# A change to a kernel

A Trainium2 kernel in raw Bass. Each change is traced through the code before it is run; then its result is given, and at the end why.

## The inputs

From the reference program:

~~~python
kernel_name = 'mk_adj_resnorm_d2_adj_r2_864c64'
~~~

The reference program's inputs, by name, type and shape:

~~~text
x: float32 [16, 512, 128]
adj: float32 [16, 512, 512]
L1_gnn_w_se: float32 [3, 128]
L1_gnn_b_se: float32 [3]
L1_gnn_conv1_w: float32 [128, 128, 1]
L1_gnn_bn1_g: float32 [128]
L1_gnn_bn1_b: float32 [128]
L1_gnn_bn1_m: float32 [128]
L1_gnn_bn1_v: float32 [128]
L1_gnn_conv2_w: float32 [128, 128, 17]
L1_gnn_bn2_g: float32 [128]
L1_gnn_bn2_b: float32 [128]
L1_gnn_bn2_m: float32 [128]
L1_gnn_bn2_v: float32 [128]
L1_gnn_w_msg: float32 [128, 128]
L1_gnn_b_msg: float32 [128]
L1_gnn_w_ih: float32 [384, 256]
L1_gnn_b_ih: float32 [384]
L1_gnn_w_hh: float32 [384, 128]
L1_gnn_b_hh: float32 [384]
~~~

## The kernel

This version passes the check below. Parts that the changes do not touch are left out, as marked.

~~~python
from contextlib import ExitStack
import numpy as np
import concourse.bass as bass
from concourse import mybir
F32 = mybir.dt.float32
F32R = mybir.dt.float32r
ALU = mybir.AluOpType
ACT = mybir.ActivationFunctionType
AX = mybir.AxisListType
B, N, D = 16, 512, 128
T = N // 128
SE = 3
TAPS = 17
PAD = TAPS // 2
HT = (TAPS + 1) // 2
HALF = N // 2
HW = HALF + PAD
EPS = 1e-5
MIN_NORM = 1e-15
MAX_NORM = 1.0 - 0.004
ARTANH_MAX = float(np.float32(1 - 1e-07))
SERIES_BELOW = 0.25
SERIES = [1.0 / (2 * k + 1) for k in range(8)]
(V_G1, V_B1, V_M1, V_V1, V_G2, V_B2, V_M2, V_V2, V_IR, V_IZ, V_IN, V_HR, V_HZ, V_HN, V_SE) = range(15)
N_VEC = 15
(C_MU, C_NU, C_AA, C_BA, C_CA, C_AB, C_BB, C_CB) = range(8)
(W_SC1, W_BI1, W_SC2, W_BI2, W_HR, W_HZ, W_N, W_HHN, W_NU, W_T1, W_T2, W_T3, W_T4) = range(13)
# ... lines 28 to 42 left out
def build(nc, x, adj_t, w_conv2, w_gru, w_small, vectors, b_msg, rows_const, ident_in, out):
    with ExitStack() as ctx:
        def sem(name):
            return ctx.enter_context(nc.semaphore(name))
        def sb(name, shape, dt=F32, where=ctx):
            return where.enter_context(nc.sbuf_tensor(name, shape, dt))
        def psum(name):
            return ctx.enter_context(nc.psum_tensor(name, [128, 512], F32))
# ... lines 51 to 53 left out
        bank_x = psum("bank_x")
# ... lines 55 to 57 left out
        adj_sb = [sb(f"adj_sb{i}", [128, T, N]) for i in range(2)]
# ... lines 59 to 69 left out
        der = sb("der", [128, 13])
# ... lines 71 to 85 left out
        y1 = sb("y1", [128, T, 128])
        st1 = sb("st1", [128, T, 6])
        mv1 = sb("mv1", [128, 3, T])
        ve1 = sb("ve1", [128, T])
        rstd1 = sb("rstd1", [128, T])
        x1_rows = [sb(f"x1_rows{i}", [128, T, 128]) for i in range(2)]
# ... lines 92 to 94 left out
        h = sb("h", [128, 3, HW])
        h_hi = sb("h_hi", [128, 3, HW], F32R)
        h_lo = sb("h_lo", [128, 3, HW], F32R)
        x1_bias = sb("x1_bias", [128, N])
        sm = [sb(f"sm{i}", [128, B * T]) for i in range(8)]
        pow_half = sb("pow_half", [128, B * T])
        nbias2 = sb("nbias2", [128, T])
        prep = ExitStack()
        EARLY = 2
        CHUNKS = [(2, 6), (6, 11), (11, B)]
        x_all = [sb(f"x_all{c}", [128, (b1 - b0) * T, 128], where=prep) for c, (b0, b1) in enumerate(CHUNKS)]
        x_sq = [sb(f"x_sq{i}", [128, T, 128], where=prep) for i in range(EARLY)]
        w2_st = sb("w2_st", [128, TAPS, 128], where=prep)
# ... lines 108 to 119 left out
        q_hi = sb("q_hi", [128, N], F32R)
# ... lines 121 to 137 left out
        y2 = sb("y2", [128, T, 128])
        st2 = sb("st2", [128, T, 6])
        mv2 = sb("mv2", [128, 3, T])
        ve2 = sb("ve2", [128, T])
        rstd2 = sb("rstd2", [128, T])
        y_out = [sb(f"y_out{i}", [128, T, 128]) for i in range(2)]
        names = """prep_x0 prep_x1 prep_x2 prep_rows prep_ident prep_bmsg prep_w2 prep_gru prep_small prep_vec adj_in0 adj_in1
            x_in0 x_in1 stored0 stored1
            sq_early sq_done ssum_early ssum_done ss_ready small_step root_done ln_done ln_ready art_done pool_const pad_done
            vec_step vec_eps vec_pow vec_done filt_done filt_split conv_hi_done gru_hi_done small_lo_done conv_lo_done gru_lo_done
            xt_done xt_hi_done xt_lo_done adj_hi_done adj_lo_done pow_ns pow_v1 pow_v2 xd_done
            conv1_done se_done msg_mm ghn_mm conv_p1 conv2_done dist_mm supp_mm srow_mm out_mm nmp_mm
            r_mm z_mm n_mm x1t_mm
            tr_done tz_done h_done smix_done small_hi_done nn_done msg_hi_done ghn_done tatb_done exp_done
            supp_out ss_done th_done xc_hi_done nm_hi_done x1t_out
            un_done npre_done hhi_done hlo_done hsum_done shi_done slo_done q_done qhi_done da_done dadb_done
            msgv_done msglo_done gate_done o_done am_done amhi_done amlo_done norm_done rnorm_done fac_done
            y1_done st1_done mv1_done ve1_done x1_done cz_done cv_done xc_lo_done
            y2_done st2_done mv2_done ve2_done nb2_done out_done nm_lo_done x1t_lo_done""".split()
        S = {n: sem(n) for n in names}
        def at(b, per, k):
            return b * per + k
        xr_dram = x.rearrange("b (t p) d -> b p t d", p=128)
        adj_dram = adj_t.rearrange("b (t p) i -> b p t i", p=128)
        out_dram = out.rearrange("b (t p) d -> b p t d", p=128)
        def row_of(dram, b):
            return dram[b] if isinstance(b, int) else dram[bass.ds(b, 1)].rearrange("a p t d -> (a p) t d")
        def cast_r(ap):
            return ap
        block = ctx.enter_context(nc.Block())
        @block.sync
        def _(sp):
            def load_x(b, par):
                sp.dma_start(x_rows[par][:], row_of(xr_dram, b)).then_inc(S[f"x_in{par}"], 16)
            def load_adj(b, par):
                sp.dma_start(adj_sb[par][:], row_of(adj_dram, b)).then_inc(S[f"adj_in{par}"], 16)
            def load(n, par):
                sp.wait_ge(S["y1_done"], at(n - 2, T, T))
                load_x(n, par)
                sp.wait_ge(S["am_done"], at(n - 2, T, T))
                sp.wait_ge(S["adj_lo_done"], at(n - 2, T, T))
                load_adj(n, par)
            def store(b, par):
                sp.wait_ge(S["out_done"], at(b, T, T))
                sp.dma_start(row_of(out_dram, b), y_out[par][:]).then_inc(S[f"stored{par}"], 16)
            sp.dma_start(vec[:], vectors).then_inc(S["prep_vec"], 16)
            sp.dma_start(rows[:], rows_const).then_inc(S["prep_rows"], 16)
            load_x(0, 0)
            load_x(1, 1)
            load_adj(0, 0)
            sp.dma_start(small_st[:], w_small).then_inc(S["prep_small"], 16)
            sp.dma_start(w2_st[:], w_conv2).then_inc(S["prep_w2"], 16)
            sp.dma_start(ident[:], ident_in).then_inc(S["prep_ident"], 16)
            sp.dma_start(gru_st[:], w_gru).then_inc(S["prep_gru"], 16)
            sp.dma_start(bmsg[:], b_msg.rearrange("(a c d) -> a c d", a=1, c=1).to_broadcast([128, T, 128])
                         ).then_inc(S["prep_bmsg"], 16)
            for c, (b0, b1) in enumerate(CHUNKS):
                sp.dma_start(x_all[c][:], x[b0:b1].rearrange("b (t p) d -> p (b t) d", p=128)
# ... lines 196 to 209 left out
        def _(pool):
# ... lines 211 to 216 left out
            def roots(part, b0, b1):
                pool.wait_ge(S["ss_ready"], part)
                c = slice(b0 * T, b1 * T)
                pool.tensor_tensor(sm[1][:, c], sm[0][:, c], pow_half[:, c], ALU.pow).then_inc(S["root_done"], 1)
            def xt_split(n, par, turn):
                pool.wait_ge(S[f"x_in{par}"], turn)
                if isinstance(n, int):
                    pool.wait_ge(S["art_done"], 1 if n < EARLY else 2)
                if not (isinstance(n, int) and n == 0):
                    pool.wait_ge(S["supp_mm"], n)
                a = art[:, n * T:(n + 1) * T] if isinstance(n, int) else art[:, bass.ds(n * T, T)]
                a_all = a.unsqueeze(2).to_broadcast([128, T, 128])
                pool.tensor_tensor(xt[:], x_rows[par][:], a_all, ALU.mult).then_inc(S["xt_done"], 1)
                pool.tensor_tensor(xt_hi[:], x_rows[par][:], a_all, ALU.mult).then_inc(S["xt_hi_done"], 1)
                pool.wait_ge(S["xt_done"], n + 1)
                pool.wait_ge(S["xt_hi_done"], n + 1)
                pool.tensor_tensor(xt_lo[:], xt[:], xt_hi[:].bitcast(F32), ALU.subtract).then_inc(S["xt_lo_done"], 1)
            def adj_low(n, par):
                for t in range(T):
                    pool.wait_ge(S["adj_hi_done"], at(n, T, t + 1))
                    pool.tensor_tensor(adj_lo[:, t, :], adj_sb[par][:, t, :], adj_hi[:, t, :].bitcast(F32),
                                       ALU.subtract).then_inc(S["adj_lo_done"], 1)
            def front_pows(n):
                pool.wait_ge(S["ss_done"], at(n, T, T))
                pool.tensor_tensor(norm0[:], ss[:], pow_half[:, 0:T], ALU.pow).then_inc(S["pow_ns"], 1)
                pool.wait_ge(S["ve1_done"], n + 1)
                pool.tensor_tensor(rstd1[:], ve1[:], neg_half_pow[:], ALU.pow).then_inc(S["pow_v1"], 1)
            def tail_xd(t, par):
                pool.wait_ge(S["nn_done"], t + 1)
                pool.tensor_tensor(xd[:], x1t[par][:], nn[:], ALU.subtract).then_inc(S["xd_done"], 1)
            def tail_pow(t):
                pool.wait_ge(S["ve2_done"], t + 1)
                pool.tensor_tensor(rstd2[:], ve2[:], neg_half_pow[:], ALU.pow).then_inc(S["pow_v2"], 1)
            def step(b, par, first=False, front=True, ahead=None):
                n, t = b + 1, b - 1
                if not first:
                    tail_xd(t, 1 - par)
                if front:
                    front_pows(n)
                if ahead is not None:
                    xt_split(b + 2, par, ahead)
                if not first:
                    tail_pow(t)
                if ahead is not None:
                    adj_low(b + 2, par)
            roots(1, 0, EARLY)
            adj_low(0, 0)
            xt_split(0, 0, 16)
            front_pows(0)
            xt_split(1, 1, 16)
            adj_low(1, 1)
            roots(2, EARLY, B)
            step(0, 0, first=True, ahead=32)
            with pool.Fori(1, B - 3, 2) as b:
                step(b, 1, ahead=8 * b + 24)
# ... lines 272 to 278 left out
        def _(act):
            act.wait_ge(S["x_in0"], 16)
            act.activation(x_sq[0][:], x_rows[0][:], ACT.Square).then_inc(S["sq_early"], 1)
            act.wait_ge(S["x_in1"], 16)
            act.activation(x_sq[1][:], x_rows[1][:], ACT.Square).then_inc(S["sq_early"], 1)
            def logs(part, b0, b1):
                act.wait_ge(S["ln_ready"], part)
                c = slice(b0 * T, b1 * T)
                act.activation(sm[5][:, c], sm[4][:, c], ACT.Ln).then_inc(S["ln_done"], 1)
            def adj_high(n, par, turn):
                act.wait_ge(S[f"adj_in{par}"], turn)
                if not (isinstance(n, int) and n == 0):
                    act.wait_ge(S["supp_mm"], n)
                for t in range(T):
                    act.activation(adj_hi[:, t, :], adj_sb[par][:, t, :], ACT.Copy).then_inc(S["adj_hi_done"], 1)
            def front_support(n):
                act.wait_ge(S["supp_mm"], n + 1)
                act.activation(supp[:], bank_p[:], ACT.Copy).then_inc(S["supp_out"], 1)
            def front_squares(n):
                act.wait_ge(S["srow_mm"], n + 1)
                for t in range(T):
                    act.activation(supp_sq[:, t, :], bank_x[:, t * 128:(t + 1) * 128], ACT.Square,
                                   accum_out=ss[:, t:t + 1]).then_inc(S["ss_done"], 1)
            def front_tanh(n):
                act.wait_ge(S["norm_done"], n + 1)
                act.activation(th[:], norm[:], ACT.Tanh).then_inc(S["th_done"], 1)
            def front_x1t(n, par):
                act.wait_ge(S["x1t_mm"], n + 1)
                act.activation(x1t_hi[par][:], bank_x[:], ACT.Copy)
                act.activation(x1t[par][:], bank_x[:], ACT.Copy).then_inc(S["x1t_out"], 1)
                act.activation(x1_bias[:], bank_x[:], ACT.Identity, bias=der[:, W_BI2:W_BI2 + 1]
                               ).then_inc(S["x1t_out"], 1)
            def tail_rz(t):
                act.wait_ge(S["r_mm"], t + 1)
                act.activation(tr[:], bank_a[0][:], ACT.Tanh, bias=der[:, W_HR:W_HR + 1], scale=0.5
                               ).then_inc(S["tr_done"], 1)
                act.wait_ge(S["z_mm"], t + 1)
                act.activation(tz[:], bank_a[1][:], ACT.Tanh, bias=der[:, W_HZ:W_HZ + 1], scale=0.5
                               ).then_inc(S["tz_done"], 1)
            def tail_n(t):
                act.wait_ge(S["npre_done"], t + 1)
                act.activation(nn[:], un[:], ACT.Tanh, bias=vec[:, V_IN:V_IN + 1]).then_inc(S["nn_done"], 1)
            def main_h(b):
                act.wait_ge(S["conv1_done"], b + 1)
                act.activation(h[:, 0:2, PAD // 2:PAD // 2 + HALF], bank_x[:].rearrange("p (m g) -> p g m", g=2),
                               ACT.Relu, bias=der[:, W_BI1:W_BI1 + 1], scale=der[:, W_SC1:W_SC1 + 1]
                               ).then_inc(S["h_done"], 1)
            def main_mix(b):
                act.wait_ge(S["se_done"], b + 1)
                act.activation(s_mix[:], bank_y[:], ACT.Identity, bias=der[:, W_NU:W_NU + 1],
                               scale=rows[:, C_MU:C_MU + 1]).then_inc(S["smix_done"], 1)
            def main_ghn(b):
                act.wait_ge(S["ghn_mm"], b + 1)
                act.activation(ghn[:], bank_v[:], ACT.Identity, bias=der[:, W_HHN:W_HHN + 1], scale=0.5
                               ).then_inc(S["ghn_done"], 1)
            def main_msg(b):
                act.wait_ge(S["msgv_done"], b + 1)
                act.activation(msg_hi[:], msg[:], ACT.Relu).then_inc(S["msg_hi_done"], 1)
            def main_tab(b):
                act.wait_ge(S["q_done"], b + 1)
                act.activation(ta[:], q[:], ACT.Identity, bias=rows[:, C_BA:C_BA + 1], scale=rows[:, C_AA:C_AA + 1]
                               ).then_inc(S["tatb_done"], 1)
                act.activation(tb[:], q[:], ACT.Identity, bias=rows[:, C_BB:C_BB + 1], scale=rows[:, C_AB:C_AB + 1]
                               ).then_inc(S["tatb_done"], 1)
            def main_exp(b, t):
                act.wait_ge(S["dist_mm"], at(b, T, t + 1))
                act.activation(e[:, t, :], bank_a[t % 2][:], ACT.Exp, scale=2.0).then_inc(S["exp_done"], 1)
            def main_amhi(b, t):
                act.wait_ge(S["am_done"], at(b, T, t + 1))
                act.activation(am_hi[:, t, :], e[:, t, :], ACT.Copy).then_inc(S["amhi_done"], 1)
            def main_conv_hi(b):
                act.wait_ge(S["cv_done"], b + 1)
                act.activation(xc_hi[:], cv[:], ACT.Relu).then_inc(S["xc_hi_done"], 1)
            def main_nm_hi(b):
                act.wait_ge(S["nmp_mm"], b + 1)
                act.activation(nm_hi[:], bank_y[:], ACT.Copy).then_inc(S["nm_hi_done"], 1)
            def tail_out(t, par, stored):
                act.wait_ge(S["nb2_done"], t + 1)
                if stored is not None:
                    act.wait_ge(S[f"stored{par}"], stored)
                for k in range(T):
                    act.activation(y_out[par][:, k, :], y2[:, k, :], ACT.Identity, bias=nbias2[:, k:k + 1],
                                   scale=rstd2[:, k:k + 1]).then_inc(S["out_done"], 1)
            def step(b, par, first=False, front=True, ahead=None, stored=None):
                n, t = b + 1, b - 1
                if not first:
                    tail_rz(t)
                main_h(b)
                main_mix(b)
                if not first:
                    tail_n(t)
                main_tab(b)
                main_msg(b)
                main_ghn(b)
                if front:
                    front_support(n)
                main_exp(b, 0)
                main_exp(b, 1)
                if front:
                    front_squares(n)
                main_amhi(b, 0)
                main_amhi(b, 1)
                main_exp(b, 2)
                main_exp(b, 3)
                if front:
                    front_tanh(n)
                main_amhi(b, 2)
                main_amhi(b, 3)
                if first:
                    logs(2, EARLY, B)
                main_conv_hi(b)
                main_nm_hi(b)
                if front:
                    front_x1t(n, 1 - par)
                if ahead is not None:
                    adj_high(b + 2, par, ahead)
                if not first:
                    tail_out(t, 1 - par, stored)
            logs(1, 0, EARLY)
            adj_high(0, 0, 16)
            act.wait_ge(S["prep_small"], 16)
            act.activation(small_hi[:], small_st[:], ACT.Copy).then_inc(S["small_hi_done"], 1)
            act.wait_ge(S["filt_split"], 1)
            act.activation(conv_hi[:, 1:3, :, :], filt[:], ACT.Copy).then_inc(S["conv_hi_done"], 1)
            act.activation(conv_hi[:, 0, :, :], w2_st[:, 0:TAPS:2, :], ACT.Copy).then_inc(S["conv_hi_done"], 1)
            act.wait_ge(S["prep_gru"], 16)
            act.activation(gru_hi[:], gru_st[:], ACT.Copy).then_inc(S["gru_hi_done"], 1)
            for c in range(len(CHUNKS)):
                act.wait_ge(S[f"prep_x{c}"], 16)
                act.activation(x_all[c][:], x_all[c][:], ACT.Square).then_inc(S["sq_done"], 1)
                if c == 0:
                    front_support(0)
                    front_squares(0)
                    front_tanh(0)
            act.wait_ge(S["vec_done"], 1)
            front_x1t(0, 0)
            adj_high(1, 1, 16)
            step(0, 0, first=True, ahead=32)
            step(1, 1, ahead=32)
            step(2, 0, ahead=48)
            with act.Fori(3, B - 3, 2) as b:
                step(b, 1, ahead=8 * b + 24, stored=8 * b - 8)
                step(b + 1, 0, ahead=8 * b + 40, stored=8 * b - 8)
            step(B - 3, 1, ahead=16 * (B // 2), stored=8 * (B - 3) - 8)
            step(B - 2, 0, stored=8 * (B - 3) - 8)
            step(B - 1, 1, front=False, stored=8 * (B - 1) - 8)
            tail_rz(B - 1)
            tail_n(B - 1)
            tail_out(B - 1, 1, 8 * (B - 1) - 8)
        @block.vector
        def _(dve):
            steps = [0]
            def small(ins):
                steps[0] += 1
                ins.then_inc(S["small_step"], 1)
                dve.wait_ge(S["small_step"], steps[0])
            for buf in (h, h_hi, h_lo):
                v = buf[:] if buf is h else buf[:].bitcast(F32)
                dve.memset(v[:, :, 0:PAD // 2], 0.0)
                dve.memset(v[:, :, PAD // 2 + HALF:HW], 0.0).then_inc(S["pad_done"], 1)
            dve.wait_ge(S["prep_vec"], 16)
            dve.wait_ge(S["prep_rows"], 16)
            dve.tensor_scalar(der[:, W_T1:W_T1 + 1], vec[:, V_V1:V_V1 + 1], EPS, None, ALU.add).then_inc(S["vec_eps"], 1)
            dve.tensor_scalar(der[:, W_T2:W_T2 + 1], vec[:, V_V2:V_V2 + 1], EPS, None, ALU.add).then_inc(S["vec_eps"], 1)
            def roots_in(part, b0, b1):
                c = slice(b0 * T, b1 * T)
                dve.tensor_scalar(sm[0][:, c], sm[0][:, c], MIN_NORM * MIN_NORM, None, ALU.max
                                  ).then_inc(S["ss_ready"], 1)
# ... lines 447 to 463 left out
            def art_out(part, b0, b1):
                c = slice(b0 * T, b1 * T)
                dve.wait_ge(S["ln_done"], part)
                small(dve.scalar_tensor_tensor(sm[5][:, c], sm[5][:, c], 0.5, sm[2][:, c], ALU.mult, ALU.mult))
                small(dve.tensor_tensor(sm[6][:, c], sm[6][:, c], sm[5][:, c], ALU.subtract))
                small(dve.tensor_tensor(sm[6][:, c], sm[6][:, c], sm[7][:, c], ALU.mult))
                dve.tensor_tensor(art[:, c], sm[5][:, c], sm[6][:, c], ALU.add).then_inc(S["art_done"], 1)
# ... lines 471 to 502 left out
            def front_factor(n):
                dve.wait_ge(S["pow_ns"], n + 1)
                dve.tensor_scalar(norm[:], norm0[:], MIN_NORM, None, ALU.max).then_inc(S["norm_done"], 1)
                dve.wait_ge(S["norm_done"], n + 1)
                dve.reciprocal(rnorm[:], norm[:]).then_inc(S["rnorm_done"], 1)
                dve.wait_ge(S["rnorm_done"], n + 1)
                dve.wait_ge(S["th_done"], n + 1)
                dve.scalar_tensor_tensor(fac[:], th[:], MAX_NORM, rnorm[:], ALU.min, ALU.mult).then_inc(S["fac_done"], 1)
            def front_y1(n, par):
                dve.wait_ge(S["fac_done"], n + 1)
                for t in range(T):
                    dve.scalar_tensor_tensor(y1[:, t, :], bank_x[:, t * 128:(t + 1) * 128], fac[:, t:t + 1],
                                             x_rows[par][:, t, :], ALU.mult, ALU.add).then_inc(S["y1_done"], 1)
            def stats(y, st, mv, ve, b, y_sem, y_per, st_sem, mv_sem, ve_sem):
                for t in range(T):
                    dve.wait_ge(S[y_sem], at(b, y_per, min(t + 1, y_per)))
                    dve.bn_stats(st[:, t, :], y[:, t, :]).then_inc(S[st_sem], 1)
                dve.wait_ge(S[st_sem], at(b, T, T))
                dve.tensor_tensor(mv[:, 0, :], st[:, :, 1], st[:, :, 4], ALU.add)
                dve.tensor_tensor(mv[:, 1, :], st[:, :, 1], st[:, :, 4], ALU.subtract)
                dve.tensor_tensor(mv[:, 2, :], st[:, :, 2], st[:, :, 5], ALU.add).then_inc(S[mv_sem], 1)
                dve.wait_ge(S[mv_sem], at(b, 2, 1))
                dve.tensor_scalar(mv[:, 0, :], mv[:, 0, :], 0.5, None, ALU.mult)
                dve.scalar_tensor_tensor(mv[:, 1, :], mv[:, 1, :], 0.25, mv[:, 1, :], ALU.mult, ALU.mult)
                dve.tensor_scalar(mv[:, 2, :], mv[:, 2, :], 1.0 / D, EPS, ALU.mult, ALU.add).then_inc(S[mv_sem], 1)
                dve.wait_ge(S[mv_sem], at(b, 2, 2))
                dve.tensor_tensor(ve[:], mv[:, 1, :], mv[:, 2, :], ALU.add).then_inc(S[ve_sem], 1)
            def front_x1(n, par):
                if not (isinstance(n, int) and n < 2):
                    dve.wait_ge(S["y2_done"], n - 1)
                dve.wait_ge(S["pow_v1"], n + 1)
                for t in range(T):
                    dve.tensor_scalar(x1_rows[par][:, t, :], y1[:, t, :], mv1[:, 0, t:t + 1], rstd1[:, t:t + 1],
                                      ALU.subtract, ALU.mult).then_inc(S["x1_done"], 1)
            def front_x1lo(n, par):
                dve.wait_ge(S["x1t_out"], at(n, 2, 1))
                dve.tensor_tensor(x1t_lo[par][:], x1t[par][:], x1t_hi[par][:].bitcast(F32), ALU.subtract
                                  ).then_inc(S["x1t_lo_done"], 1)
            def tail_un(t):
                dve.wait_ge(S["tr_done"], t + 1)
                dve.wait_ge(S["ghn_done"], t + 1)
                dve.scalar_tensor_tensor(un[:], tr[:], 1.0, ghn[:], ALU.add, ALU.mult).then_inc(S["un_done"], 1)
                dve.wait_ge(S["un_done"], t + 1)
                dve.wait_ge(S["n_mm"], t + 1)
                dve.tensor_tensor(un[:], bank_p[:], un[:], ALU.add).then_inc(S["npre_done"], 1)
            def tail_o(t):
                dve.wait_ge(S["xd_done"], t + 1)
                dve.wait_ge(S["tz_done"], t + 1)
                dve.scalar_tensor_tensor(xd[:], tz[:], 1.0, xd[:], ALU.add, ALU.mult).then_inc(S["gate_done"], 1)
                dve.wait_ge(S["gate_done"], t + 1)
                dve.scalar_tensor_tensor(o[:], xd[:], 0.5, nn[:], ALU.mult, ALU.add).then_inc(S["o_done"], 1)
            def tail_y2(t, par):
                dve.wait_ge(S["out_mm"], t + 1)
                dve.tensor_tensor(y2[:], bank_w[:].rearrange("p (t d) -> p t d", t=T), x1_rows[par][:], ALU.add
                                  ).then_inc(S["y2_done"], 1)
            def tail_stats(t):
                stats(y2, st2, mv2, ve2, t, "y2_done", 1, "st2_done", "mv2_done", "ve2_done")
            def tail_bias(t):
                dve.wait_ge(S["pow_v2"], t + 1)
                dve.scalar_tensor_tensor(nbias2[:], mv2[:, 0, :], -1.0, rstd2[:], ALU.mult, ALU.mult
                                         ).then_inc(S["nb2_done"], 1)
            def main_h(b):
                dve.wait_ge(S["h_done"], b + 1)
                dve.tensor_copy(h_hi[:, 0:2, :], h[:, 0:2, :]).then_inc(S["hhi_done"], 1)
                dve.wait_ge(S["hhi_done"], b + 1)
                dve.tensor_tensor(h_lo[:, 0:2, :], h[:, 0:2, :], h_hi[:, 0:2, :].bitcast(F32), ALU.subtract
                                  ).then_inc(S["hlo_done"], 1)
                dve.tensor_tensor(h[:, 2, :], h[:, 0, :], h[:, 1, :], ALU.add).then_inc(S["hsum_done"], 1)
                dve.wait_ge(S["hsum_done"], b + 1)
                dve.tensor_copy(h_hi[:, 2, :], h[:, 2, :]).then_inc(S["shi_done"], 1)
                dve.wait_ge(S["shi_done"], b + 1)
                dve.tensor_tensor(h_lo[:, 2, :], h[:, 2, :], h_hi[:, 2, :].bitcast(F32), ALU.subtract
                                  ).then_inc(S["slo_done"], 1)
            def main_q(b):
                dve.wait_ge(S["smix_done"], b + 1)
                dve.scalar_tensor_tensor(q[:], bank_y[:], vec[:, V_SE:V_SE + 1], s_mix[:], ALU.add, ALU.mult
                                         ).then_inc(S["q_done"], 1)
                dve.wait_ge(S["q_done"], b + 1)
                dve.tensor_copy(q_hi[:], q[:]).then_inc(S["qhi_done"], 1)
            def main_dab(b):
                dve.wait_ge(S["qhi_done"], b + 1)
                dve.wait_ge(S["tatb_done"], at(b, 2, 2))
                dve.scalar_tensor_tensor(da[:], q_hi[:].bitcast(F32), rows[:, C_CA:C_CA + 1], ta[:], ALU.mult, ALU.add
                                         ).then_inc(S["da_done"], 1)
                dve.scalar_tensor_tensor(db[:], q_hi[:].bitcast(F32), rows[:, C_CB:C_CB + 1], tb[:], ALU.mult, ALU.add
                                         ).then_inc(S["dadb_done"], 1)
            def main_msgv(b):
                if isinstance(b, int) and b == 0:
                    dve.wait_ge(S["prep_bmsg"], 16)
                dve.wait_ge(S["msg_mm"], b + 1)
                dve.tensor_tensor(msg[:], bank_w[:].rearrange("p (t d) -> p t d", t=T), bmsg[:], ALU.add
                                  ).then_inc(S["msgv_done"], 1)
            def main_msglo(b):
                dve.wait_ge(S["msg_hi_done"], b + 1)
                dve.scalar_tensor_tensor(msg_lo[:], msg[:], 0.0, msg_hi[:].bitcast(F32), ALU.max, ALU.subtract
                                         ).then_inc(S["msglo_done"], 1)
            def main_am(b, par, t):
                dve.wait_ge(S["exp_done"], at(b, T, t + 1))
                dve.tensor_tensor(e[:, t, :], e[:, t, :], adj_sb[par][:, t, :], ALU.mult).then_inc(S["am_done"], 1)
            def main_amlo(b, t):
                dve.wait_ge(S["amhi_done"], at(b, T, t + 1))
                dve.tensor_tensor(am_lo[:, t, :], e[:, t, :], am_hi[:, t, :].bitcast(F32), ALU.subtract
                                  ).then_inc(S["amlo_done"], 1)
# ... lines 606 to 618 left out
            def main_conv_lo(b):
                dve.wait_ge(S["xc_hi_done"], b + 1)
                dve.scalar_tensor_tensor(xc_lo[:], cv[:], 0.0, xc_hi[:].bitcast(F32), ALU.max, ALU.subtract
                                         ).then_inc(S["xc_lo_done"], 1)
            def main_nm_lo(b):
                dve.wait_ge(S["nm_hi_done"], b + 1)
                dve.tensor_tensor(nm_lo[:], bank_y[:], nm_hi[:].bitcast(F32), ALU.subtract).then_inc(S["nm_lo_done"], 1)
            def step(b, par, first=False, front=True):
                n, t = b + 1, b - 1
                if not first:
                    tail_un(t)
                main_h(b)
                main_q(b)
                main_msgv(b)
                main_dab(b)
                if not first:
                    tail_o(t)
                main_msglo(b)
                main_am(b, par, 0)
                main_am(b, par, 1)
                main_amlo(b, 0)
                if front:
                    front_factor(n)
                    front_y1(n, 1 - par)
                    stats(y1, st1, mv1, ve1, n, "y1_done", T, "st1_done", "mv1_done", "ve1_done")
                main_am(b, par, 2)
                main_am(b, par, 3)
                if not first:
                    tail_y2(t, 1 - par)
                main_amlo(b, 1)
                main_amlo(b, 2)
                if front:
                    front_x1(n, 1 - par)
                main_amlo(b, 3)
                if first:
                    dve.wait_ge(S["ssum_done"], len(CHUNKS))
                    art_out(2, EARLY, B)
                main_conv(b)
                main_conv_lo(b)
                if not first:
                    tail_stats(t)
                main_nm_lo(b)
                if front:
                    front_x1lo(n, 1 - par)
                if not first:
                    tail_bias(t)
            for c, (b0, b1) in enumerate(CHUNKS):
                dve.wait_ge(S["sq_done"], c + 1)
                dve.tensor_reduce(sm[0][:, b0 * T:b1 * T], x_all[c][:], AX.X, ALU.add).then_inc(S["ssum_done"], 1)
                if c == 0:
                    front_factor(0)
                    front_y1(0, 0)
                    stats(y1, st1, mv1, ve1, 0, "y1_done", T, "st1_done", "mv1_done", "ve1_done")
                    front_x1(0, 0)
            dve.wait_ge(S["ssum_done"], len(CHUNKS))
            roots_in(2, EARLY, B)
            front_x1lo(0, 0)
            dve.wait_ge(S["gru_hi_done"], 1)
            dve.tensor_tensor(gru_lo[:], gru_st[:], gru_hi[:].bitcast(F32), ALU.subtract).then_inc(S["gru_lo_done"], 1)
            log_in(2, EARLY, B)
            step(0, 0, first=True)
# ... lines 680 to 689 left out
        def _(pe):
            def passes(out_ap, w_hi, w_lo, v_hi, v_lo, start=True, stop=True):
                pe.matmul(out_ap, w_hi, v_hi, start=start, stop=False)
                pe.matmul(out_ap, w_lo, v_hi, start=False, stop=False)
                return pe.matmul(out_ap, w_hi, v_lo, start=False, stop=stop)
            def front_support(n):
                pe.wait_ge(S["xt_lo_done"], n + 1)
                for t in range(T):
                    pe.wait_ge(S["adj_lo_done"], at(n, T, t + 1))
                    last = passes(bank_p[:], xt_hi[:, t, :], xt_lo[:, t, :], adj_hi[:, t, :], adj_lo[:, t, :],
                                  start=t == 0, stop=t == T - 1)
                last.then_inc(S["supp_mm"], 1)
            def front_rows(n):
                pe.wait_ge(S["supp_out"], n + 1)
                for t in range(T):
                    last = pe.transpose(bank_x[:, t * 128:(t + 1) * 128], supp[:, t * 128:(t + 1) * 128], ident[:])
                last.then_inc(S["srow_mm"], 1)
            def front_x1t(n, par):
                for t in range(T):
                    pe.wait_ge(S["x1_done"], at(n, T, t + 1))
                    last = pe.transpose(bank_x[:, t * 128:(t + 1) * 128], x1_rows[par][:, t, :], ident[:])
                last.then_inc(S["x1t_mm"], 1)
            def tail_rows(t):
                pe.wait_ge(S["o_done"], t + 1)
                for k in range(T):
                    last = pe.transpose(bank_w[:, k * 128:(k + 1) * 128], o[:, k * 128:(k + 1) * 128], ident[:])
                last.then_inc(S["out_mm"], 1)
            def conv_part(b, p, which):
                out_ap = (bank_p[:, 0:HALF], bank_c[:, 0:HALF], bank_c[:, HALF:N])[p]
                sig = (2, 1, 0)[p]
                w = conv_lo if which == 1 else conv_hi
                v = h_lo if which == 2 else h_hi
                for s in range(HT):
                    last = pe.matmul(out_ap, w[:, p, s, :], v[:, sig, s:s + HALF],
                                     start=which == 0 and s == 0, stop=which == 2 and s == HT - 1)
                return last
            def dist(b, t):
                pe.matmul(bank_a[t % 2][:], da[:, t * 128:(t + 1) * 128], db[:], start=True, stop=True
                          ).then_inc(S["dist_mm"], 1)
            def gate(out_ap, g, src, v_hi, v_lo, start, stop):
                return passes(out_ap, gru_hi[:, 3 * src + g, :], gru_lo[:, 3 * src + g, :], v_hi, v_lo, start, stop)
            def step(b, par, first=False, front=True):
# ... lines 732 to 759 left out
                    pe.wait_ge(S["tr_done"], b)
                dist(b, 0)
                if not first:
                    pe.wait_ge(S["tz_done"], b)
                dist(b, 1)
                if front:
                    pe.wait_ge(S["h_done"], b + 1)
                    front_rows(n)
                conv_part(b, 1, 2)
                conv_part(b, 2, 0)
                for k in (2, 3):
                    pe.wait_ge(S["exp_done"], at(b, T, k - 1))
                    dist(b, k)
                if not first:
# ... lines 774 to 777 left out
                if not front:
                    pe.wait_ge(S["npre_done"], b)
                pe.wait_ge(S["slo_done"], b + 1)
                conv_part(b, 0, 0)
                conv_part(b, 0, 1)
                conv_part(b, 0, 2).then_inc(S["conv2_done"], 1)
                pe.wait_ge(S["q_done"], b + 1)
                pe.wait_ge(S["msglo_done"], b + 1)
                for k in range(T):
                    pe.wait_ge(S["amlo_done"], at(b, T, k + 1))
                    ins = passes(bank_y[:], msg_hi[:, k, :], msg_lo[:, k, :], am_hi[:, k, :], am_lo[:, k, :],
                                 start=k == 0, stop=k == T - 1)
                ins.then_inc(S["nmp_mm"], 1)
                if front:
                    front_x1t(n, 1 - par)
                pe.wait_ge(S["exp_done"], at(b, T, 4))
                gate(bank_a[0][:], 0, 0, xh[:], xl[:], True, False)
                gate(bank_a[1][:], 1, 0, xh[:], xl[:], True, False)
                pe.wait_ge(S["cv_done"], b + 1)
                pe.wait_ge(S["xc_lo_done"], b + 1)
                gate(bank_a[0][:], 0, 1, xc_hi[:], xc_lo[:], False, False)
                gate(bank_p[:], 2, 1, xc_hi[:], xc_lo[:], True, False)
                gate(bank_a[1][:], 1, 1, xc_hi[:], xc_lo[:], False, False)
                pe.wait_ge(S["nm_lo_done"], b + 1)
                gate(bank_a[0][:], 0, 2, nm_hi[:], nm_lo[:], False, True).then_inc(S["r_mm"], 1)
                gate(bank_p[:], 2, 2, nm_hi[:], nm_lo[:], False, True).then_inc(S["n_mm"], 1)
                gate(bank_a[1][:], 1, 2, nm_hi[:], nm_lo[:], False, True).then_inc(S["z_mm"], 1)
            front_support(0)
            pe.wait_ge(S["prep_ident"], 16)
            front_rows(0)
            front_x1t(0, 0)
# ... lines 809 to 817 left out
def kernel(**inputs):
# ... lines 819 to 845 left out
    args = [nc.dram_tensor(f"in_{k}", a.shape, _mybir.dt.from_np(a.dtype), kind="ExternalInput").ap()
            for k, a in arrays.items()]
    args.append(nc.dram_tensor("out_0", (B, N, D), _mybir.dt.float32, kind="ExternalOutput").ap())
# ... lines 849 to 852 left out
~~~

## The check

Each version is built for the chip and then run in the instruction-level simulator with its race detector on. The run must end, and the outputs must be finite and agree with the reference within bounds. A version can fail by a data race, a semaphore race, a deadlock, NaN or inf, wrong values, a read of memory that it has not written, or a refusal by the build. The simulator fills memory that was never written with NaN and refuses most reads of bytes that still belong to an earlier tile.

## Change 1, to the kernel above

~~~diff
--- before.py
+++ after.py
@@ -98,6 +98,7 @@
         x1_bias = sb("x1_bias", [128, N])
         sm = [sb(f"sm{i}", [128, B * T]) for i in range(8)]
         pow_half = sb("pow_half", [128, B * T])
+        nbias1 = sb("nbias1", [128, T])
         nbias2 = sb("nbias2", [128, T])
         prep = ExitStack()
         EARLY = 2
@@ -141,7 +142,8 @@
         ve2 = sb("ve2", [128, T])
         rstd2 = sb("rstd2", [128, T])
         y_out = [sb(f"y_out{i}", [128, T, 128]) for i in range(2)]
-        names = """prep_x0 prep_x1 prep_x2 prep_rows prep_ident prep_bmsg prep_w2 prep_gru prep_small prep_vec adj_in0 adj_in1
+        names = """prep_x0 prep_x1 prep_x2 prep_rows prep_ident prep_bmsg prep_w2 prep_gru prep_small prep_vec adj_in0_half0 adj_in0_half1
+            adj_in1_half0 adj_in1_half1
             x_in0 x_in1 stored0 stored1
             sq_early sq_done ssum_early ssum_done ss_ready small_step root_done ln_done ln_ready art_done pool_const pad_done
             vec_step vec_eps vec_pow vec_done filt_done filt_split conv_hi_done gru_hi_done small_lo_done conv_lo_done gru_lo_done
@@ -153,7 +155,7 @@
             un_done npre_done hhi_done hlo_done hsum_done shi_done slo_done q_done qhi_done da_done dadb_done
             msgv_done msglo_done gate_done o_done am_done amhi_done amlo_done norm_done rnorm_done fac_done
             y1_done st1_done mv1_done ve1_done x1_done cz_done cv_done xc_lo_done
-            y2_done st2_done mv2_done ve2_done nb2_done out_done nm_lo_done x1t_lo_done""".split()
+            y2_done st2_done mv2_done ve2_done nb1_done nb2_done out_done nm_lo_done x1t_lo_done""".split()
         S = {n: sem(n) for n in names}
         def at(b, per, k):
             return b * per + k
@@ -170,13 +172,19 @@
             def load_x(b, par):
                 sp.dma_start(x_rows[par][:], row_of(xr_dram, b)).then_inc(S[f"x_in{par}"], 16)
             def load_adj(b, par):
-                sp.dma_start(adj_sb[par][:], row_of(adj_dram, b)).then_inc(S[f"adj_in{par}"], 16)
+                for half in range(2):
+                    load_adj_half(b, par, half)
+            def load_adj_half(b, par, half):
+                tiles = slice(half * T // 2, (half + 1) * T // 2)
+                sp.dma_start(adj_sb[par][:, tiles, :], row_of(adj_dram, b)[:, tiles, :]
+                             ).then_inc(S[f"adj_in{par}_half{half}"], 16)
             def load(n, par):
                 sp.wait_ge(S["y1_done"], at(n - 2, T, T))
                 load_x(n, par)
-                sp.wait_ge(S["am_done"], at(n - 2, T, T))
-                sp.wait_ge(S["adj_lo_done"], at(n - 2, T, T))
-                load_adj(n, par)
+                for half in range(2):
+                    sp.wait_ge(S["am_done"], at(n - 2, T, (half + 1) * T // 2))
+                    sp.wait_ge(S["adj_lo_done"], at(n - 2, T, (half + 1) * T // 2))
+                    load_adj_half(n, par, half)
             def store(b, par):
                 sp.wait_ge(S["out_done"], at(b, T, T))
                 sp.dma_start(row_of(out_dram, b), y_out[par][:]).then_inc(S[f"stored{par}"], 16)
@@ -231,14 +239,23 @@
                 pool.wait_ge(S["xt_done"], n + 1)
                 pool.wait_ge(S["xt_hi_done"], n + 1)
                 pool.tensor_tensor(xt_lo[:], xt[:], xt_hi[:].bitcast(F32), ALU.subtract).then_inc(S["xt_lo_done"], 1)
-            def adj_low(n, par):
-                for t in range(T):
+            def adj_low(n, par, tiles=range(T)):
+                for t in tiles:
                     pool.wait_ge(S["adj_hi_done"], at(n, T, t + 1))
                     pool.tensor_tensor(adj_lo[:, t, :], adj_sb[par][:, t, :], adj_hi[:, t, :].bitcast(F32),
                                        ALU.subtract).then_inc(S["adj_lo_done"], 1)
-            def front_pows(n):
+            def main_hsum(b):
+                pool.wait_ge(S["h_done"], b + 1)
+                pool.tensor_tensor(h[:, 2, :], h[:, 0, :], h[:, 1, :], ALU.add).then_inc(S["hsum_done"], 1)
+                pool.tensor_tensor(h_hi[:, 2, :], h[:, 0, :], h[:, 1, :], ALU.add).then_inc(S["shi_done"], 1)
+                pool.wait_ge(S["hsum_done"], b + 1)
+                pool.wait_ge(S["shi_done"], b + 1)
+                pool.tensor_tensor(h_lo[:, 2, :], h[:, 2, :], h_hi[:, 2, :].bitcast(F32), ALU.subtract
+                                   ).then_inc(S["slo_done"], 1)
+            def front_pow_norm(n):
                 pool.wait_ge(S["ss_done"], at(n, T, T))
                 pool.tensor_tensor(norm0[:], ss[:], pow_half[:, 0:T], ALU.pow).then_inc(S["pow_ns"], 1)
+            def front_pow_rstd(n):
                 pool.wait_ge(S["ve1_done"], n + 1)
                 pool.tensor_tensor(rstd1[:], ve1[:], neg_half_pow[:], ALU.pow).then_inc(S["pow_v1"], 1)
             def tail_xd(t, par):
@@ -251,18 +268,25 @@
                 n, t = b + 1, b - 1
                 if not first:
                     tail_xd(t, 1 - par)
-                if front:
-                    front_pows(n)
+                main_hsum(b)
+                if ahead is not None and not first:
+                    xt_split(b + 2, par, ahead)
+                if front:
+                    front_pow_norm(n)
+                    front_pow_rstd(n)
+                if ahead is not None and first:
+                    xt_split(b + 2, par, ahead)
                 if ahead is not None:
-                    xt_split(b + 2, par, ahead)
+                    adj_low(b + 2, par, (0, 1))
                 if not first:
                     tail_pow(t)
                 if ahead is not None:
-                    adj_low(b + 2, par)
+                    adj_low(b + 2, par, (2, 3))
             roots(1, 0, EARLY)
             adj_low(0, 0)
             xt_split(0, 0, 16)
-            front_pows(0)
+            front_pow_norm(0)
+            front_pow_rstd(0)
             xt_split(1, 1, 16)
             adj_low(1, 1)
             roots(2, EARLY, B)
@@ -285,11 +309,11 @@
                 act.wait_ge(S["ln_ready"], part)
                 c = slice(b0 * T, b1 * T)
                 act.activation(sm[5][:, c], sm[4][:, c], ACT.Ln).then_inc(S["ln_done"], 1)
-            def adj_high(n, par, turn):
-                act.wait_ge(S[f"adj_in{par}"], turn)
+            def adj_high(n, par, turn, half):
+                act.wait_ge(S[f"adj_in{par}_half{half}"], turn)
                 if not (isinstance(n, int) and n == 0):
                     act.wait_ge(S["supp_mm"], n)
-                for t in range(T):
+                for t in range(half * T // 2, (half + 1) * T // 2):
                     act.activation(adj_hi[:, t, :], adj_sb[par][:, t, :], ACT.Copy).then_inc(S["adj_hi_done"], 1)
             def front_support(n):
                 act.wait_ge(S["supp_mm"], n + 1)
@@ -302,6 +326,13 @@
             def front_tanh(n):
                 act.wait_ge(S["norm_done"], n + 1)
                 act.activation(th[:], norm[:], ACT.Tanh).then_inc(S["th_done"], 1)
+            def front_x1(n, par):
+                if not (isinstance(n, int) and n < 2):
+                    act.wait_ge(S["y2_done"], n - 1)
+                act.wait_ge(S["nb1_done"], n + 1)
+                for t in range(T):
+                    act.activation(x1_rows[par][:, t, :], y1[:, t, :], ACT.Identity, bias=nbias1[:, t:t + 1],
+                                   scale=rstd1[:, t:t + 1]).then_inc(S["x1_done"], 1)
             def front_x1t(n, par):
                 act.wait_ge(S["x1t_mm"], n + 1)
                 act.activation(x1t_hi[par][:], bank_x[:], ACT.Copy)
@@ -320,9 +351,10 @@
                 act.activation(nn[:], un[:], ACT.Tanh, bias=vec[:, V_IN:V_IN + 1]).then_inc(S["nn_done"], 1)
             def main_h(b):
                 act.wait_ge(S["conv1_done"], b + 1)
-                act.activation(h[:, 0:2, PAD // 2:PAD // 2 + HALF], bank_x[:].rearrange("p (m g) -> p g m", g=2),
-                               ACT.Relu, bias=der[:, W_BI1:W_BI1 + 1], scale=der[:, W_SC1:W_SC1 + 1]
-                               ).then_inc(S["h_done"], 1)
+                for buf, done in ((h, "h_done"), (h_hi, "hhi_done")):
+                    act.activation(buf[:, 0:2, PAD // 2:PAD // 2 + HALF], bank_x[:].rearrange("p (m g) -> p g m", g=2),
+                                   ACT.Relu, bias=der[:, W_BI1:W_BI1 + 1], scale=der[:, W_SC1:W_SC1 + 1]
+                                   ).then_inc(S[done], 1)
             def main_mix(b):
                 act.wait_ge(S["se_done"], b + 1)
                 act.activation(s_mix[:], bank_y[:], ACT.Identity, bias=der[:, W_NU:W_NU + 1],
@@ -336,6 +368,7 @@
                 act.activation(msg_hi[:], msg[:], ACT.Relu).then_inc(S["msg_hi_done"], 1)
             def main_tab(b):
                 act.wait_ge(S["q_done"], b + 1)
+                act.activation(q_hi[:], q[:], ACT.Copy).then_inc(S["qhi_done"], 1)
                 act.activation(ta[:], q[:], ACT.Identity, bias=rows[:, C_BA:C_BA + 1], scale=rows[:, C_AA:C_AA + 1]
                                ).then_inc(S["tatb_done"], 1)
                 act.activation(tb[:], q[:], ACT.Identity, bias=rows[:, C_BB:C_BB + 1], scale=rows[:, C_AB:C_AB + 1]
@@ -386,16 +419,21 @@
                 main_amhi(b, 3)
                 if first:
                     logs(2, EARLY, B)
+                if ahead is not None:
+                    adj_high(b + 2, par, ahead, 0)
+                if front:
+                    front_x1(n, 1 - par)
                 main_conv_hi(b)
+                if ahead is not None:
+                    adj_high(b + 2, par, ahead, 1)
                 main_nm_hi(b)
                 if front:
                     front_x1t(n, 1 - par)
-                if ahead is not None:
-                    adj_high(b + 2, par, ahead)
                 if not first:
                     tail_out(t, 1 - par, stored)
             logs(1, 0, EARLY)
-            adj_high(0, 0, 16)
+            adj_high(0, 0, 16, 0)
+            adj_high(0, 0, 16, 1)
             act.wait_ge(S["prep_small"], 16)
             act.activation(small_hi[:], small_st[:], ACT.Copy).then_inc(S["small_hi_done"], 1)
             act.wait_ge(S["filt_split"], 1)
@@ -410,9 +448,11 @@
                     front_support(0)
                     front_squares(0)
                     front_tanh(0)
+            front_x1(0, 0)
             act.wait_ge(S["vec_done"], 1)
             front_x1t(0, 0)
-            adj_high(1, 1, 16)
+            adj_high(1, 1, 16, 0)
+            adj_high(1, 1, 16, 1)
             step(0, 0, first=True, ahead=32)
             step(1, 1, ahead=32)
             step(2, 0, ahead=48)
@@ -527,13 +567,10 @@
                 dve.tensor_scalar(mv[:, 2, :], mv[:, 2, :], 1.0 / D, EPS, ALU.mult, ALU.add).then_inc(S[mv_sem], 1)
                 dve.wait_ge(S[mv_sem], at(b, 2, 2))
                 dve.tensor_tensor(ve[:], mv[:, 1, :], mv[:, 2, :], ALU.add).then_inc(S[ve_sem], 1)
-            def front_x1(n, par):
-                if not (isinstance(n, int) and n < 2):
-                    dve.wait_ge(S["y2_done"], n - 1)
+            def front_bias(n):
                 dve.wait_ge(S["pow_v1"], n + 1)
-                for t in range(T):
-                    dve.tensor_scalar(x1_rows[par][:, t, :], y1[:, t, :], mv1[:, 0, t:t + 1], rstd1[:, t:t + 1],
-                                      ALU.subtract, ALU.mult).then_inc(S["x1_done"], 1)
+                dve.scalar_tensor_tensor(nbias1[:], mv1[:, 0, :], -1.0, rstd1[:], ALU.mult, ALU.mult
+                                         ).then_inc(S["nb1_done"], 1)
             def front_x1lo(n, par):
                 dve.wait_ge(S["x1t_out"], at(n, 2, 1))
                 dve.tensor_tensor(x1t_lo[par][:], x1t[par][:], x1t_hi[par][:].bitcast(F32), ALU.subtract
@@ -562,23 +599,13 @@
                 dve.scalar_tensor_tensor(nbias2[:], mv2[:, 0, :], -1.0, rstd2[:], ALU.mult, ALU.mult
                                          ).then_inc(S["nb2_done"], 1)
             def main_h(b):
-                dve.wait_ge(S["h_done"], b + 1)
-                dve.tensor_copy(h_hi[:, 0:2, :], h[:, 0:2, :]).then_inc(S["hhi_done"], 1)
                 dve.wait_ge(S["hhi_done"], b + 1)
                 dve.tensor_tensor(h_lo[:, 0:2, :], h[:, 0:2, :], h_hi[:, 0:2, :].bitcast(F32), ALU.subtract
                                   ).then_inc(S["hlo_done"], 1)
-                dve.tensor_tensor(h[:, 2, :], h[:, 0, :], h[:, 1, :], ALU.add).then_inc(S["hsum_done"], 1)
-                dve.wait_ge(S["hsum_done"], b + 1)
-                dve.tensor_copy(h_hi[:, 2, :], h[:, 2, :]).then_inc(S["shi_done"], 1)
-                dve.wait_ge(S["shi_done"], b + 1)
-                dve.tensor_tensor(h_lo[:, 2, :], h[:, 2, :], h_hi[:, 2, :].bitcast(F32), ALU.subtract
-                                  ).then_inc(S["slo_done"], 1)
             def main_q(b):
                 dve.wait_ge(S["smix_done"], b + 1)
                 dve.scalar_tensor_tensor(q[:], bank_y[:], vec[:, V_SE:V_SE + 1], s_mix[:], ALU.add, ALU.mult
                                          ).then_inc(S["q_done"], 1)
-                dve.wait_ge(S["q_done"], b + 1)
-                dve.tensor_copy(q_hi[:], q[:]).then_inc(S["qhi_done"], 1)
             def main_dab(b):
                 dve.wait_ge(S["qhi_done"], b + 1)
                 dve.wait_ge(S["tatb_done"], at(b, 2, 2))
@@ -637,18 +664,19 @@
                 main_am(b, par, 0)
                 main_am(b, par, 1)
                 main_amlo(b, 0)
+                main_amlo(b, 1)
                 if front:
                     front_factor(n)
                     front_y1(n, 1 - par)
-                    stats(y1, st1, mv1, ve1, n, "y1_done", T, "st1_done", "mv1_done", "ve1_done")
                 main_am(b, par, 2)
                 main_am(b, par, 3)
+                if front:
+                    stats(y1, st1, mv1, ve1, n, "y1_done", T, "st1_done", "mv1_done", "ve1_done")
                 if not first:
                     tail_y2(t, 1 - par)
-                main_amlo(b, 1)
                 main_amlo(b, 2)
                 if front:
-                    front_x1(n, 1 - par)
+                    front_bias(n)
                 main_amlo(b, 3)
                 if first:
                     dve.wait_ge(S["ssum_done"], len(CHUNKS))
@@ -669,7 +697,7 @@
                     front_factor(0)
                     front_y1(0, 0)
                     stats(y1, st1, mv1, ve1, 0, "y1_done", T, "st1_done", "mv1_done", "ve1_done")
-                    front_x1(0, 0)
+                    front_bias(0)
             dve.wait_ge(S["ssum_done"], len(CHUNKS))
             roots_in(2, EARLY, B)
             front_x1lo(0, 0)
@@ -763,7 +791,7 @@
                     pe.wait_ge(S["tz_done"], b)
                 dist(b, 1)
                 if front:
-                    pe.wait_ge(S["h_done"], b + 1)
+                    pe.wait_ge(S["hhi_done"], b + 1)
                     front_rows(n)
                 conv_part(b, 1, 2)
                 conv_part(b, 2, 0)
@@ -788,11 +816,11 @@
                     ins = passes(bank_y[:], msg_hi[:, k, :], msg_lo[:, k, :], am_hi[:, k, :], am_lo[:, k, :],
                                  start=k == 0, stop=k == T - 1)
                 ins.then_inc(S["nmp_mm"], 1)
-                if front:
-                    front_x1t(n, 1 - par)
                 pe.wait_ge(S["exp_done"], at(b, T, 4))
                 gate(bank_a[0][:], 0, 0, xh[:], xl[:], True, False)
                 gate(bank_a[1][:], 1, 0, xh[:], xl[:], True, False)
+                if front:
+                    front_x1t(n, 1 - par)
                 pe.wait_ge(S["cv_done"], b + 1)
                 pe.wait_ge(S["xc_lo_done"], b + 1)
                 gate(bank_a[0][:], 0, 1, xc_hi[:], xc_lo[:], False, False)
~~~

### Trace

1. Hunks in order.
 - `nbias1` [128, T] is added before `prep` (16 bytes per partition).
 - `adj_in0`/`adj_in1` become four semaphores, one per buffer and half; `nb1_done` is new.
 - SP: `load_adj` splits into tiles 0–1 and 2–3; `load` waits for each half separately.
 - Pool: `adj_low` takes tile lists; `main_hsum` is new (h, h_hi, h_lo group 2); the pows split; `step` is reordered.
 - ACT: `adj_high` by halves; `front_x1` moves here; `main_h` writes `h_hi[:, 0:2]`; `main_tab` writes `q_hi`; `step` is reordered.
 - DVE: `front_x1` becomes `front_bias`; `main_h` and `main_q` shrink; `main_amlo(b, 1)` and `stats` move.
 - PE: `front_rows` waits on `hhi_done`; `front_x1t` moves behind two gates.

2. Adjacency halves. With T = 4, `half * T // 2` gives tiles 0:2 and 2:4. For n = 2, half 0 waits for am_done 2 and adj_lo_done 2, half 1 for 4 and 4; for n = 9 the values are 30 and 32. Does anything still read a half being overwritten? DVE reads tile t in `main_am`, Pool in `adj_low`, ACT in `adj_high`. Pool's `adj_hi_done` wait before each `adj_lo_done` carries ACT's read. All increments come from one engine in tile order, so count 4(n-2)+2 means tiles 0 and 1.

3. Each half has its own semaphore: 16 on the first load, 32 on the next for that parity. ACT waits `turn` on both halves, so 32 is met only by two whole DMAs. The DMA skill page warns about two in-flight DMAs on one semaphore; here the am_done wait puts the second load of a half after ACT's wait for the first, through exp_done. DVE `main_am` has no direct wait on the load, but exp_done of b comes after ACT's `adj_high(b)`, which waited for both halves.

4. adj_hi and adj_lo reuse. ACT writes adj_hi for b+2 after `supp_mm` ≥ b+2, so PE has finished batch b+1, and Pool's read of adj_hi for b+1 came before PE's via adj_lo_done. Pool writes adj_lo for b+2 after `xt_split(b + 2)`, which waits for the same supp_mm, in both orderings of `step`.

5. `main_hsum`. Who writes h[:, 0:2] including the pads? ACT writes the interior and signals h_done, Pool waits h_done b+1. The pads are DVE memsets; Pool has already waited for `ss_ready` and ve1_done, which DVE increments after them. h_hi pads in groups 0–1 now keep the memset value 0, no longer recopied; the memset loop covers all three groups of h_hi, so PE does not meet unwritten bytes. `h_lo[:, 0:2, :]` then yields 0 there.

6. Can Pool overwrite h_hi[:, 2] or h_lo[:, 2] while PE reads batch b-1? Group 2 is read by `conv_part(b, 0, ...)`. h_done of b follows conv1_done of b. The conv1 issue is in left-out lines, but conv1 writes bank_x, which `front_x1t` fills at the end of step b-1 for ACT to read, so conv1 of b must follow that and hence conv2 of b-1. PE matmuls complete in program order by the TensorE skill page. The same chain protects h: PE waited `slo_done` b, which follows Pool's two reads of h, before conv1 of b. DVE's read of h is before hlo_done; `conv_part(b, 1, 2)` reads h_lo, and its wait lies in left-out lines.

7. Group 2 order within Pool: `h_lo` is computed after waits on hsum_done and shi_done; the second add reads only groups 0 and 1. Pool writing an F32R output is what `xt_hi` does, and all operands are SBUF, so Pool's lack of a PSUM port does not matter.

8. `main_h` on ACT reads bank_x twice. PE's next writer, `front_rows`, now waits for hhi_done b+1, incremented by the second read. DVE waits hhi_done, later on ACT's FIFO than the h write, so both operands exist. `qhi_done` comes from ACT alone; DVE `main_dab` waits for it. DVE overwrites q for b+1 only after smix_done of b+1, which ACT issues after `main_tab(b)`. q_hi may lie on released `prep` bytes; its writer waits q_done, itself after the DVE work that preceded the old copy.

9. `front_x1` on ACT. It waits nb1_done n+1; DVE made that after pow_v1 n+1, so rstd1, nbias1, mv1 and y1 are all written. Arithmetic: y1·rstd1 − mean·rstd1, the old value. Can DVE overwrite y1 for n+1 early? `front_y1` follows `fac_done`, whose maker waits th_done n+2; ACT's tanh for n+1 is issued after `front_x1(n)`, and the ScalarE queue is FIFO. rstd1, nbias1 come still later. x1_rows[1 - par] is also read by `tail_y2(b - 1)`; the wait `y2_done` ≥ n-1 = b counts exactly that trip. For n = 0, 1 there is no earlier occupant.

10. bank_x in the tail of the step: PE `front_x1t(n)` writes it after x1_done, which follows nb1_done and so DVE's y1 reads; ACT's squares preceded tanh. The gates moved ahead wait exp_done 4b+4, so bank_a is free.

11. Waiting cycles, step 0. ACT: h, h_hi, then tables, exps, squares; Pool: hsum, norm pow, later rstd pow, then `xt_split(2)`. `art_done` 2 comes from DVE after `front_bias(1)`, which needs the rstd pow; the `first` branch does the pow first. ACT's `logs(2)` needs `log_in`, before DVE step 0. No cycle there. Before it, ACT `front_x1(0, 0)` follows all three squares, while DVE's `front_bias(0)` waits only on Pool.

12. Middle step, b = 5. Pool `xt_split(7)` waits x_in and supp_mm 7: x needs y1_done 24, from step 4, and supp_mm 7 is PE's `front_support(6)`, fed by Pool in step 4. SP lines are partly left out, but the old ACT ran `adj_high(b + 2)` before `tail_out(b - 1)`, so load(7) cannot stand behind store(4). DVE: am 0, 1, amlo 0, 1 need ACT amhi 1, before tanh; `front_factor` needs tanh, after exps 2, 3; those need dist only. amhi 2 on ACT follows tanh and needs am 2, after `front_y1`. Pool `adj_low` (0, 1) needs ACT's half 0, placed before `front_x1`; `tail_pow` needs ve2, after xc_hi; `adj_low` (2, 3) needs half 1, after conv_hi. No edge points back.

13. Last steps: b = 14 and 15 load nothing ahead, so `adj_high` is skipped; b = 15 with `front=False` skips `front_x1` and `front_rows`. Pool's final calls are left out; `main_hsum(15)` needs a `step` there, which the printed `front` parameter points to.

14. Weighing: no fault was met. The riskiest new access is ACT's read of y1 against DVE's next `front_y1`; `dve.wait_ge(S["th_done"], n + 1)` closes it. Left-out PE and Pool lines keep some doubt. The forecast is that the version passes.

Verdict before the run: it passes the check (chance of passing: 87 in 100).

### Result

The version passed the check.

## Why change 1 passed

A near version failed with a semaphore race:

~~~text
SemaphoreRace: Activation (I-423) waits for semaphore $110 adj_in0 >= 16, which can be met by SP (I-56) (incremented it to 16) and also by SP (I-57) (incremented it to 32): on hardware the wait may pass after either.
~~~

From that version to this one:

~~~diff
--- before.py
+++ after.py
@@ -143,5 +143,6 @@
         rstd2 = sb("rstd2", [128, T])
         y_out = [sb(f"y_out{i}", [128, T, 128]) for i in range(2)]
-        names = """prep_x0 prep_x1 prep_x2 prep_rows prep_ident prep_bmsg prep_w2 prep_gru prep_small prep_vec adj_in0 adj_in1
+        names = """prep_x0 prep_x1 prep_x2 prep_rows prep_ident prep_bmsg prep_w2 prep_gru prep_small prep_vec adj_in0_half0 adj_in0_half1
+            adj_in1_half0 adj_in1_half1
             x_in0 x_in1 stored0 stored1
             sq_early sq_done ssum_early ssum_done ss_ready small_step root_done ln_done ln_ready art_done pool_const pad_done
@@ -177,11 +178,11 @@
                 tiles = slice(half * T // 2, (half + 1) * T // 2)
                 sp.dma_start(adj_sb[par][:, tiles, :], row_of(adj_dram, b)[:, tiles, :]
-                             ).then_inc(S[f"adj_in{par}"], 16)
+                             ).then_inc(S[f"adj_in{par}_half{half}"], 16)
             def load(n, par):
                 sp.wait_ge(S["y1_done"], at(n - 2, T, T))
                 load_x(n, par)
-                sp.wait_ge(S["adj_lo_done"], at(n - 2, T, T))
                 for half in range(2):
                     sp.wait_ge(S["am_done"], at(n - 2, T, (half + 1) * T // 2))
+                    sp.wait_ge(S["adj_lo_done"], at(n - 2, T, (half + 1) * T // 2))
                     load_adj_half(n, par, half)
             def store(b, par):
@@ -310,5 +311,5 @@
                 act.activation(sm[5][:, c], sm[4][:, c], ACT.Ln).then_inc(S["ln_done"], 1)
             def adj_high(n, par, turn, half):
-                act.wait_ge(S[f"adj_in{par}"], turn - 16 + 16 * half)
+                act.wait_ge(S[f"adj_in{par}_half{half}"], turn)
                 if not (isinstance(n, int) and n == 0):
                     act.wait_ge(S["supp_mm"], n)
@@ -432,6 +433,6 @@
                     tail_out(t, 1 - par, stored)
             logs(1, 0, EARLY)
-            adj_high(0, 0, 32, 0)
-            adj_high(0, 0, 32, 1)
+            adj_high(0, 0, 16, 0)
+            adj_high(0, 0, 16, 1)
             act.wait_ge(S["prep_small"], 16)
             act.activation(small_hi[:], small_st[:], ACT.Copy).then_inc(S["small_hi_done"], 1)
@@ -451,13 +452,13 @@
             act.wait_ge(S["vec_done"], 1)
             front_x1t(0, 0)
-            adj_high(1, 1, 32, 0)
-            adj_high(1, 1, 32, 1)
-            step(0, 0, first=True, ahead=64)
-            step(1, 1, ahead=64)
-            step(2, 0, ahead=96)
+            adj_high(1, 1, 16, 0)
+            adj_high(1, 1, 16, 1)
+            step(0, 0, first=True, ahead=32)
+            step(1, 1, ahead=32)
+            step(2, 0, ahead=48)
             with act.Fori(3, B - 3, 2) as b:
-                step(b, 1, ahead=16 * b + 48, stored=8 * b - 8)
-                step(b + 1, 0, ahead=16 * b + 80, stored=8 * b - 8)
-            step(B - 3, 1, ahead=32 * (B // 2), stored=8 * (B - 3) - 8)
+                step(b, 1, ahead=8 * b + 24, stored=8 * b - 8)
+                step(b + 1, 0, ahead=8 * b + 40, stored=8 * b - 8)
+            step(B - 3, 1, ahead=16 * (B // 2), stored=8 * (B - 3) - 8)
             step(B - 2, 0, stored=8 * (B - 3) - 8)
             step(B - 1, 1, front=False, stored=8 * (B - 1) - 8)
~~~

Splitting each adjacency load into two DMAs could most easily have broken at the semaphore. In the near version both halves of a buffer incremented `S[f"adj_in{par}"]`, and ACT waited `turn - 16 + 16 * half`, which for the first half of batch 0 is 16. SP's I-56 raised `adj_in0` to 16 and I-57 to 32 with nothing ordering the two, so the message says the wait at I-423 can be met by either.

The rule comes from that message and the DMA skill page: two in-flight DMAs on one semaphore let a partial count be filled by the other's engine completions. On a chip tiles 0 and 1 could then be read before they landed (not run there).

This version increments `S[f"adj_in{par}_half{half}"]` and ACT waits for `turn` on each: 16, 32, 48, up to 128. A half's next load follows `sp.wait_ge(S["am_done"], at(n - 2, T, (half + 1) * T // 2))`. That count follows exp_done, which ACT raises after its own earlier wait on that half. So one DMA is outstanding per semaphore and each threshold has one meaning. The per-half `adj_lo_done` wait keeps Pool's reads ahead of the overwrite.

The trace in hindsight. Step 3 decided it: a semaphore per half, with the am_done wait separating successive loads. Recounted: for n = 9 the waits are 30 and 32; load(7) needs y1_done 24; the last `ahead` is 16 * 8 = 128, the eighth load of odd parity. Steps 6, 12 and 13 rested partly on left-out lines (where conv1 is issued, SP's load and store order, Pool's final calls). The pass settles those doubts for the simulator; it settles nothing about the chip.

To carry over. When one DMA is split into several that may be in flight together, check that each has its own semaphore, or that every wait on a shared one is for the full total, and that a later load on it is ordered after the earlier wait or after the increments which that wait counted.
